# A change to a kernel

A Trainium2 kernel in Tile for eight cores. Each change is traced through the code before it is run; then its result is given, and at the end why.

## The inputs

From the reference program:

~~~python
kernel_name = 'mk_adj_preln_d1_adj_r2_6f2ef9'
~~~

The reference program's inputs, by name, type and shape, before any split over the cores:

~~~text
x: bfloat16 [16, 512, 384]
adj: bfloat16 [16, 512, 512]
L0_gnn_Wl: bfloat16 [2, 384, 384]
L0_gnn_bl: bfloat16 [2, 384]
L0_gnn_Ws: bfloat16 [2, 384, 384]
L0_gnn_bs: bfloat16 [2, 384]
L0_gnn_Wr: bfloat16 [2, 384, 384]
L0_gnn_br: bfloat16 [2, 384]
L0_gnn_ln_w: bfloat16 [2, 384]
L0_gnn_ln_b: bfloat16 [2, 384]
~~~

## The kernel

This version passes the check below.

~~~python
import contextlib
from concourse import bass, mybir
from concourse.libnrt import (
    PhysicalAddress,
    get_dma_mask_from_physical,
    logical_to_physical_core_id,
)
BF = mybir.dt.bfloat16
F32 = mybir.dt.float32
AF = mybir.ActivationFunctionType
OP = mybir.AluOpType
AX = mybir.AxisListType
S = 512
D = 384
NT = 4
NE = 3
W = 386
SCALE = float(D) ** -0.5
PT_DVE = {(0, 1): (1, 3), (1, 0): (1, 3)}
HT_DVE = {0: (1,), 1: (1,)}
BIAS_DVE = {}
def input_shard_spec():
    dp = (("core_a", "core_b", "hbm"), None, None)
    return {"x": dp, "adj": dp}
def kernel(tc, ins, outs):
    nc = tc.nc
    x, adj, out = ins["x"], ins["adj"], outs[0]
    groups = [list(range(8))]
    pieces = [(0, 0, 2), (0, 2, 2), (1, 0, 1), (1, 1, 1), (1, 2, 1), (1, 3, 1)]
    with (
        tc.tile_pool(name="const", bufs=1) as cp,
        tc.tile_pool(name="work", bufs=3) as wp,
        tc.tile_pool(name="small", bufs=8) as sp,
        tc.tile_pool(name="psum", bufs=2, space=bass.MemoryType.PSUM) as pp,
    ):
        x_sb = [cp.tile([128, NT, D], BF, name=f"x{b}") for b in range(2)]
        adj_sb = [cp.tile([128, NT, S], BF, name=f"adj{b}") for b in range(2)]
        wT = {(k, l): cp.tile([128, NE, D], BF, name=f"wT{k}{l}") for k in "lsr" for l in range(2)}
        bias = {k: cp.tile([128, 2, D], BF, name=f"bias{k}") for k in "lsr"}
        gb = cp.tile([128, 2, D], BF, name="gb")
        gbT_raw = cp.tile([128, 2, NE], BF, name="gbTr")
        gbT = cp.tile([128, 2, NE], F32, name="gbT")
        proj = {(k, b): cp.tile([128, NT, W], BF, name=f"proj{k}{b}") for k in "lsr" for b in range(2)}
        mine = {pc: cp.tile([128, pc[2], D], BF, name=f"mine{i}") for i, pc in enumerate(pieces)}
        recv = [cp.tile([128, 8, pc[2], D], BF, name=f"recv{i}") for i, pc in enumerate(pieces)]
        ident = cp.tile([128, 128], BF, name="ident")
        mul = cp.tile([128, 2, 128], BF, name="mul")
        warm = cp.tile([128, S], BF, name="warm")
        bx = [cp.tile([128, NT, D], BF, name=f"bx{b}") for b in range(2)]
        c5 = cp.tile([128, 1], F32, name="c5")
        def load_x(b):
            nc.sync.dma_start(out=x_sb[b][:], in_=x[b].rearrange("(t p) e -> p t e", p=128))
        def load_adj(b):
            nc.sync.dma_start(out=adj_sb[b][:], in_=adj[b].rearrange("(t p) e -> p t e", p=128))
        def load_w(k, l):
            src = ins[f"L0_gnn_W{k}"]
            nc.sync.dma_start_transpose(out=wT[k, l][:], in_=src[l])
        def load_gb(j):
            nc.sync.dma_start(out=gb[:, j], in_=ins[f"L0_gnn_ln_{'wb'[j]}"][1].partition_broadcast(128))
        def load_bias(l):
            for k in "lrs":
                nc.sync.dma_start(out=bias[k][:, l], in_=ins[f"L0_gnn_b{k}"][l].partition_broadcast(128))
        for t in range(NT):
            nc.sync.dma_start(out=x_sb[0][:, t], in_=x[0, t * 128 : (t + 1) * 128])
        load_w("l", 0)
        load_w("r", 0)
        load_w("s", 0)
        load_adj(0)
        load_gb(1)
        load_bias(0)
        load_x(1)
        load_adj(1)
        for j, n in enumerate("wb"):
            v = ins[f"L0_gnn_ln_{n}"]
            nc.sync.dma_start(
                out=gbT_raw[:, j], in_=v[0].rearrange("(c p) -> p c", p=128), allow_slow_non_contiguous=True
            )
        for k in "lrs":
            load_w(k, 1)
        load_bias(1)
        load_gb(0)
        nc.scalar.preload_act_table_set("natural_log_exp_and_others")
        nc.vector.memset(c5[:], 1e-5)
        nc.vector.memset(warm[:], 0.0)
        nc.gpsimd.memset(ident[:], 0.0)
        nc.gpsimd.affine_select(
            out=ident[:], in_=ident[:], compare_op=OP.not_equal, fill=1.0, base=0,
            pattern=[[-1, 128]], channel_multiplier=1,
        )
        nc.gpsimd.memset(mul[:], 1.0)
        nc.gpsimd.affine_select(
            out=mul[:, 0], in_=mul[:, 0], compare_op=OP.is_gt, fill=0.0, base=0,
            pattern=[[-1, 128]], channel_multiplier=1,
        )
        nc.gpsimd.affine_select(
            out=mul[:, 1], in_=mul[:, 1], compare_op=OP.is_gt, fill=0.0, base=0,
            pattern=[[1, 128]], channel_multiplier=-1,
        )
        for b in range(2):
            for k in "lr":
                nc.gpsimd.memset(proj[k, b][:, :, D : D + 1], 1.0)
        nc.gpsimd.tensor_copy(gbT[:], gbT_raw[:])
        last_pool = [None]
        def small(name, n=1):
            return sp.tile([128, n], F32, name=name, tag=name)
        def new_hT(b):
            return wp.tile([128, NE, S], BF, name="hT", tag=f"hT{b}", bufs=2)
        def prologue(b):
            hT = new_hT(b)
            scales = []
            for t in range(NT):
                st = sp.tile([128, 6], F32, name="st", tag="st")
                nc.vector.bn_stats(st[:], x_sb[b][:, t])
                mv = small("mv", 2)
                nc.vector.bn_aggr(mv[:], st[:])
                rs = small("rs")
                nc.scalar.activation(rs[:], mv[:, 1:2], AF.Ln, bias=c5[:])
                nc.scalar.activation(rs[:], rs[:], AF.Exp, scale=-0.5)
                scales.append((mv, rs))
            for t, (mv, rs) in enumerate(scales):
                n = wp.tile([128, D], BF, name="n", tag="n", bufs=8)
                nc.vector.tensor_scalar(n[:], x_sb[b][:, t], mv[:, 0:1], rs[:], op0=OP.subtract, op1=OP.mult)
                tp = pp.tile([128, NT, 128], BF, name="tp", tag="tp")
                for et in range(NE):
                    nc.tensor.transpose(tp[:, et], n[:, et * 128 : (et + 1) * 128], ident[:])
                dst = hT[:, :, t * 128 : (t + 1) * 128]
                if t % 2:
                    nc.scalar.activation(dst, tp[:, :NE], AF.Relu)
                else:
                    nc.vector.tensor_scalar_max(dst, tp[:, :NE], 0.0)
            hTs[b] = hT
        def layer(l, b, after=None, last=False):
            hT = hTs[b]
            PTs, ULs = [], []
            Z4 = sp.tile([128, NT], F32, name="Z4", tag="Z4")
            d4 = sp.tile([128, NT], F32, name="d4", tag="d4")
            S4 = sp.tile([128, NT], F32, name="S4", tag="S4")
            a4 = sp.tile([128, NT], F32, name="a4", tag="a4")
            m4 = sp.tile([128, NT], F32, name="m4", tag="m4")
            z4 = sp.tile([128, NT], F32, name="z4", tag="z4")
            e4 = sp.tile([128, NT], F32, name="e4", tag="e4")
            q4 = sp.tile([128, NT], F32, name="q4", tag="q4")
            for t in range(NT):
                u = pp.tile([128, S], F32, name="u", tag="u")
                for et in range(NE):
                    nc.tensor.matmul(
                        u[:], hT[:, et, t * 128 : (t + 1) * 128], hT[:, et], start=et == 0, stop=et == NE - 1
                    )
                mx = small("mx")
                nc.vector.reduce_max(mx[:], u[:], axis=AX.X)
                nm = small("nm")
                nc.vector.tensor_scalar_mul(nm[:], mx[:], -SCALE)
                E = wp.tile([128, S], BF, name="E", tag="E")
                nc.scalar.activation(E[:], u[:], AF.Exp, bias=nm[:], scale=SCALE, accum_out=Z4[:, t : t + 1])
                P = wp.tile([128, S], BF, name="P", tag="P", bufs=4)
                nc.vector.tensor_tensor(P[:], E[:], adj_sb[b][:, t], op=OP.mult)
                tp = pp.tile([128, NT, 128], BF, name="tp", tag="tp")
                others = [j for j in range(NT) if j != t]
                for i, j in enumerate(others + [t]):
                    nc.tensor.transpose(tp[:, i], P[:, j * 128 : (j + 1) * 128], ident[:])
                PT = wp.tile([128, NE, 128], BF, name="PT", tag="PT", bufs=8)
                if t in PT_DVE.get((l, b), ()):
                    nc.vector.tensor_copy(PT[:], tp[:, :NE])
                else:
                    nc.scalar.copy(PT[:], tp[:, :NE])
                UL = wp.tile([128, 2, 128], BF, name="UL", tag="UL", bufs=8)
                nc.vector.tensor_tensor(
                    UL[:], tp[:, NE].unsqueeze(1).broadcast_to([128, 2, 128]), mul[:], op=OP.mult
                )
                junk = wp.tile([128, 128], BF, name="junk", tag="junk")
                nc.vector.scalar_tensor_tensor(
                    junk[:], P[:, t * 128 : (t + 1) * 128], 1.0, ident[:], op0=OP.mult, op1=OP.mult,
                    accum_out=d4[:, t : t + 1],
                )
                if last:
                    nc.vector.scalar_tensor_tensor(
                        z4[:, t : t + 1], Z4[:, t : t + 1], 1e-10, d4[:, t : t + 1], op0=OP.mult, op1=OP.add
                    )
                PTs.append({j: PT[:, i] for i, j in enumerate(others)})
                ULs.append(UL)
            yield
            def project(k, j):
                ps = pp.tile([128, D], F32, name="pj", tag="pj")
                for dt in range(NE):
                    nc.tensor.matmul(
                        ps[:], hT[:, dt, j * 128 : (j + 1) * 128], wT[k, l][:, dt],
                        start=dt == 0, stop=dt == NE - 1,
                    )
                dst = proj[k, b][:, j, :D]
                if (k, j) in BIAS_DVE.get((l, b), ()):
                    nc.vector.tensor_tensor(dst, ps[:], bias[k][:, l], op=OP.add)
                else:
                    nc.scalar.copy(dst, ps[:])
                    last_pool[0] = nc.gpsimd.tensor_tensor(dst, dst, bias[k][:, l], op=OP.add)
            if not last:
                nc.vector.scalar_tensor_tensor(z4[:], Z4[:], 1e-10, d4[:], op0=OP.mult, op1=OP.add)
            nts = []
            c4 = wp.tile([128, NT, D], BF, name="c4", tag="c4", bufs=2)
            for j in range(NT):
                project("l", j)
            for j in range(2):
                project("r", j)
                project("s", j)
            def context(t):
                if 1 <= t < NT - 1:
                    project("r", t + 1)
                    project("s", t + 1)
                cx = pp.tile([128, D + 1], F32, name="cx", tag="cx")
                mms = [(PTs[t][j], proj["l" if j > t else "r", b][:, j, : D + 1]) for j in range(NT) if j != t]
                mms.append((ULs[t][:, 0], proj["l", b][:, t, : D + 1]))
                mms.append((ULs[t][:, 1], proj["r", b][:, t, : D + 1]))
                for i, (lt, rh) in enumerate(mms):
                    nc.tensor.matmul(cx[:], lt, rh, start=i == 0, stop=i == len(mms) - 1)
                hp = tc.high_priority() if last else contextlib.nullcontext()
                hp.__enter__()
                nc.vector.scalar_tensor_tensor(
                    c4[:, t], proj["s", b][:, t, :D], d4[:, t : t + 1], cx[:, :D],
                    op0=OP.mult, op1=OP.add, accum_out=a4[:, t : t + 1],
                )
                nc.vector.tensor_scalar_mul(m4[:, t : t + 1], a4[:, t : t + 1], -1.0 / D)
                nc.vector.tensor_tensor(S4[:, t : t + 1], cx[:, D : D + 1], z4[:, t : t + 1], op=OP.add)
                if last:
                    nc.vector.scalar_tensor_tensor(
                        e4[:, t : t + 1], S4[:, t : t + 1], 1e-12, S4[:, t : t + 1], op0=OP.mult, op1=OP.mult
                    )
                sq = wp.tile([128, D], BF, name="sq", tag="sq")
                nc.scalar.activation(
                    sq[:], c4[:, t], AF.Square, bias=m4[:, t : t + 1], accum_out=q4[:, t : t + 1]
                )
                hp.__exit__(None, None, None)
            def finish(t0, gn):
                g = slice(t0, t0 + gn)
                e = small(f"e{gn}", gn)
                if gn == 1:
                    e = e4[:, g]
                else:
                    nc.vector.scalar_tensor_tensor(e[:], S4[:, g], 1e-12, S4[:, g], op0=OP.mult, op1=OP.mult)
                rs = small(f"rs{gn}", gn)
                if gn == 1:
                    nc.scalar.activation(rs[:], q4[:, g], AF.Ln, bias=e, scale=1.0 / D)
                else:
                    nc.vector.scalar_tensor_tensor(e[:], q4[:, g], 1.0 / D, e[:], op0=OP.mult, op1=OP.add)
                    nc.scalar.activation(rs[:], e[:], AF.Ln)
                nc.scalar.activation(rs[:], rs[:], AF.Exp, scale=-0.5)
                for t in range(t0, t0 + gn):
                    n = wp.tile([128, D], BF, name="n", tag="n", bufs=8)
                    nc.vector.tensor_scalar(
                        n[:], c4[:, t], m4[:, t : t + 1], rs[:, t - t0 : t - t0 + 1], op0=OP.add, op1=OP.mult
                    )
                    if l == 0:
                        nts.append(n)
                    else:
                        pc = next(p for p in pieces if p[0] == b and p[1] <= t < p[1] + p[2])
                        nc.vector.tensor_tensor(n[:], n[:], gb[:, 0], op=OP.mult)
                        nc.vector.tensor_tensor(n[:], n[:], bx[b][:, t], op=OP.add)
                        nc.vector.tensor_tensor(mine[pc][:, t - pc[1]], n[:], x_sb[b][:, t], op=OP.max)
                if after is not None:
                    after(t0)
            if last:
                context(0)
                for t in range(1, NT):
                    context(t)
                    with tc.high_priority():
                        finish(t - 1, 1)
                with tc.high_priority():
                    finish(NT - 1, 1)
                return
            for t0 in (0, 2):
                context(t0)
                context(t0 + 1)
                yield
                finish(t0, 2)
                yield
            if l == 1:
                return
            out_hT = hTs[b] = new_hT(b)
            for et in range(NE):
                tp = pp.tile([128, NT, 128], BF, name="tp", tag="tp")
                for t in range(NT):
                    nc.tensor.transpose(tp[:, t], nts[t][:, et * 128 : (et + 1) * 128], ident[:])
                dst = out_hT[:, et].rearrange("p (a c) -> p a c", a=NT)
                if et in HT_DVE[b]:
                    nc.vector.tensor_scalar(
                        dst, tp[:], gbT[:, 0, et : et + 1], gbT[:, 1, et : et + 1], op0=OP.mult, op1=OP.add
                    )
                    nc.vector.tensor_scalar_max(dst, dst, 0.0)
                else:
                    nc.scalar.activation(
                        dst, tp[:], AF.Relu, bias=gbT[:, 1, et : et + 1], scale=gbT[:, 0, et : et + 1]
                    )
        ov = out.rearrange("(r two) (t p) e -> two t p r e", two=2, p=128)
        transfers = []
        for i in range(len(pieces)):
            transfers.append((i, 1, 4, 0, 128))
            if i < len(pieces) - 1:
                transfers.append((i, 4, 8, 0, 128))
            else:
                transfers += [(i, 4, 8, 0, 64), (i, 4, 8, 64, 128)]
        def exchange(cc, todo):
            for arm in tc.SwitchCoreId([mybir.EngineType.Pool, mybir.EngineType.SP]):
                rank = arm.logical % 8
                base = arm.logical - rank
                phys = [logical_to_physical_core_id(base + r, arm.node_id_4, trn_type="TRN2") for r in range(8)]
                masks = [get_dma_mask_from_physical(phys[r], phys[0]) for r in range(8)]
                moves = [(k, m) for k, m in enumerate(transfers) if m[0] in todo]
                if rank == 0:
                    cc.wait_entry_barrier(synchronizes=[recv[i][:] for i in todo])
                    own = set()
                    for k, (i, r0, r1, p0, p1) in moves:
                        b, t0, nt = pc = pieces[i]
                        if i not in own:
                            own.add(i)
                            for t in range(nt):
                                nc.sync.dma_start(out=ov[b, t0 + t, :, 0], in_=mine[pc][:, t])
                        n = sum(bin(m).count("1") for m in masks[r0:r1])
                        cc.wait_inc(cc.sems[k], n, acquire=[recv[i][p0:p1, r0:r1]])
                        for t in range(nt):
                            nc.sync.dma_start(out=ov[b, t0 + t, p0:p1, r0:r1], in_=recv[i][p0:p1, r0:r1, t])
                else:
                    pa = PhysicalAddress.from_phys(phys[0], node_id=arm.node_id_4)
                    for k, (i, r0, r1, p0, p1) in moves:
                        if r0 <= rank < r1:
                            cc.remote_dma(
                                recv[i][p0:p1, rank], mine[pieces[i]][p0:p1], remote_sem=cc.sems[k],
                                pid=pa.pnc, routing_id=pa.rid, dma_engine_mask=masks[rank],
                            )
        for i in range(10):
            u = pp.tile([128, S], F32, name="u", tag="u")
            nc.tensor.matmul(u[:], warm[:, :128], warm[:], start=True, stop=True)
        def residual(b):
            for t in range(NT):
                nc.gpsimd.tensor_tensor(bx[b][:, t], x_sb[b][:, t], gb[:, 1], op=OP.add)
        hTs = {}
        def run(gen, steps=None):
            n = 0
            while steps is None or n < steps:
                n += 1
                if next(gen, "end") == "end":
                    return
        prologue(0)
        residual(0)
        prologue(1)
        run(layer(0, 0))
        with tc.issue_after(last_pool[0].ins):
            residual(1)
        run(layer(0, 1))
        with tc.collective(
            replica_groups=groups, shared_outs=[r[:] for r in recv], sems=len(transfers)
        ) as cc:
            la = layer(1, 0, after=lambda t0: exchange(cc, [t0 // 2]))
            lb = layer(1, 1, last=True)
            run(la)
            run(lb)
            exchange(cc, [2, 3, 4, 5])
~~~

## The check

Each version is built for the chip and then run in the instruction-level simulator with its race detector on. The run must end, and the outputs must be finite and agree with the reference within bounds. A version can fail by a data race, a semaphore race, a deadlock, NaN or inf, wrong values, a read of memory that it has not written, or a refusal by the build. The simulator fills memory that was never written with NaN and refuses most reads of bytes that still belong to an earlier tile. Tile gives a tile its slot at its first write; tiles of one tag take their slots in the order in which the code first writes them, while other ready work may be reordered; a deadlock over slots is found when the kernel is built.

## Change 1, to the kernel above

~~~diff
--- before.py
+++ after.py
@@ -16,6 +16,7 @@
 NE = 3
 W = 386
 SCALE = float(D) ** -0.5
+P_DMA = ((0, 0), (0, 1))
 PT_DVE = {(0, 1): (1, 3), (1, 0): (1, 3)}
 HT_DVE = {0: (1,), 1: (1,)}
 BIAS_DVE = {}
@@ -120,15 +121,29 @@
             for t, (mv, rs) in enumerate(scales):
                 n = wp.tile([128, D], BF, name="n", tag="n", bufs=8)
                 nc.vector.tensor_scalar(n[:], x_sb[b][:, t], mv[:, 0:1], rs[:], op0=OP.subtract, op1=OP.mult)
+                dst = hT[:, :, t * 128 : (t + 1) * 128]
+                if b == 1:
+                    nc.vector.tensor_scalar_max(n[:], n[:], 0.0)
+                    nc.sync.dma_start_transpose(out=dst, in_=n[:])
+                    continue
                 tp = pp.tile([128, NT, 128], BF, name="tp", tag="tp")
                 for et in range(NE):
                     nc.tensor.transpose(tp[:, et], n[:, et * 128 : (et + 1) * 128], ident[:])
-                dst = hT[:, :, t * 128 : (t + 1) * 128]
                 if t % 2:
                     nc.scalar.activation(dst, tp[:, :NE], AF.Relu)
                 else:
                     nc.vector.tensor_scalar_max(dst, tp[:, :NE], 0.0)
             hTs[b] = hT
+        def transpose_p(l, b, t, P, others):
+            tp = pp.tile([128, NT, 128], BF, name="tp", tag="tp")
+            for i, j in enumerate(others + [t]):
+                nc.tensor.transpose(tp[:, i], P[:, j * 128 : (j + 1) * 128], ident[:])
+            PT = wp.tile([128, NE, 128], BF, name="PT", tag="PT", bufs=8)
+            if t in PT_DVE.get((l, b), ()):
+                nc.vector.tensor_copy(PT[:], tp[:, :NE])
+            else:
+                nc.scalar.copy(PT[:], tp[:, :NE])
+            return {j: PT[:, i] for i, j in enumerate(others)}, tp[:, NE]
         def layer(l, b, after=None, last=False):
             hT = hTs[b]
             PTs, ULs = [], []
@@ -154,18 +169,17 @@
                 nc.scalar.activation(E[:], u[:], AF.Exp, bias=nm[:], scale=SCALE, accum_out=Z4[:, t : t + 1])
                 P = wp.tile([128, S], BF, name="P", tag="P", bufs=4)
                 nc.vector.tensor_tensor(P[:], E[:], adj_sb[b][:, t], op=OP.mult)
-                tp = pp.tile([128, NT, 128], BF, name="tp", tag="tp")
                 others = [j for j in range(NT) if j != t]
-                for i, j in enumerate(others + [t]):
-                    nc.tensor.transpose(tp[:, i], P[:, j * 128 : (j + 1) * 128], ident[:])
-                PT = wp.tile([128, NE, 128], BF, name="PT", tag="PT", bufs=8)
-                if t in PT_DVE.get((l, b), ()):
-                    nc.vector.tensor_copy(PT[:], tp[:, :NE])
-                else:
-                    nc.scalar.copy(PT[:], tp[:, :NE])
+                if (l, b) in P_DMA:
+                    PD = wp.tile([128, NT, 128], BF, name="PD", tag="PD", bufs=8)
+                    nc.sync.dma_start_transpose(out=PD[:], in_=P[:])
+                    ptv = {j: PD[:, j] for j in others}
+                    diag = PD[:, t]
+                else:
+                    ptv, diag = transpose_p(l, b, t, P, others)
                 UL = wp.tile([128, 2, 128], BF, name="UL", tag="UL", bufs=8)
                 nc.vector.tensor_tensor(
-                    UL[:], tp[:, NE].unsqueeze(1).broadcast_to([128, 2, 128]), mul[:], op=OP.mult
+                    UL[:], diag.unsqueeze(1).broadcast_to([128, 2, 128]), mul[:], op=OP.mult
                 )
                 junk = wp.tile([128, 128], BF, name="junk", tag="junk")
                 nc.vector.scalar_tensor_tensor(
@@ -176,7 +190,7 @@
                     nc.vector.scalar_tensor_tensor(
                         z4[:, t : t + 1], Z4[:, t : t + 1], 1e-10, d4[:, t : t + 1], op0=OP.mult, op1=OP.add
                     )
-                PTs.append({j: PT[:, i] for i, j in enumerate(others)})
+                PTs.append(ptv)
                 ULs.append(UL)
             yield
             def project(k, j):
@@ -248,7 +262,9 @@
                         n[:], c4[:, t], m4[:, t : t + 1], rs[:, t - t0 : t - t0 + 1], op0=OP.add, op1=OP.mult
                     )
                     if l == 0:
-                        nts.append(n)
+                        if b not in raws:
+                            raws[b] = wp.tile([128, NE, S], BF, name="raw", tag="raw", bufs=2)
+                        nc.sync.dma_start_transpose(out=raws[b][:, :, t * 128 : (t + 1) * 128], in_=n[:])
                     else:
                         pc = next(p for p in pieces if p[0] == b and p[1] <= t < p[1] + p[2])
                         nc.vector.tensor_tensor(n[:], n[:], gb[:, 0], op=OP.mult)
@@ -274,19 +290,18 @@
             if l == 1:
                 return
             out_hT = hTs[b] = new_hT(b)
+            raw = raws.pop(b)
             for et in range(NE):
-                tp = pp.tile([128, NT, 128], BF, name="tp", tag="tp")
-                for t in range(NT):
-                    nc.tensor.transpose(tp[:, t], nts[t][:, et * 128 : (et + 1) * 128], ident[:])
+                tp = raw[:, et].rearrange("p (a c) -> p a c", a=NT)
                 dst = out_hT[:, et].rearrange("p (a c) -> p a c", a=NT)
                 if et in HT_DVE[b]:
                     nc.vector.tensor_scalar(
-                        dst, tp[:], gbT[:, 0, et : et + 1], gbT[:, 1, et : et + 1], op0=OP.mult, op1=OP.add
+                        dst, tp, gbT[:, 0, et : et + 1], gbT[:, 1, et : et + 1], op0=OP.mult, op1=OP.add
                     )
                     nc.vector.tensor_scalar_max(dst, dst, 0.0)
                 else:
                     nc.scalar.activation(
-                        dst, tp[:], AF.Relu, bias=gbT[:, 1, et : et + 1], scale=gbT[:, 0, et : et + 1]
+                        dst, tp, AF.Relu, bias=gbT[:, 1, et : et + 1], scale=gbT[:, 0, et : et + 1]
                     )
         ov = out.rearrange("(r two) (t p) e -> two t p r e", two=2, p=128)
         transfers = []
@@ -331,6 +346,7 @@
             for t in range(NT):
                 nc.gpsimd.tensor_tensor(bx[b][:, t], x_sb[b][:, t], gb[:, 1], op=OP.add)
         hTs = {}
+        raws = {}
         def run(gen, steps=None):
             n = 0
             while steps is None or n < steps:
~~~

### Trace

1. Hunks in order.
 - `P_DMA = ((0, 0), (0, 1))` is a new constant, holding (l, b) pairs.
 - `prologue`: for `b == 1`, `n` gets relu in place and then `nc.sync.dma_start_transpose` into a slice of `hT1`; no `tp` is used.
 - `transpose_p` holds the old TensorE path: tag `tp` in PSUM, tag `PT` in SBUF.
 - `layer`: for layer 0 the P transpose goes by DMA into a new tag `PD` (8 slots of [128, 4, 128] bf16); `UL` reads `diag`.
 - `PTs.append(ptv)` replaces the dict built from `PT`.
 - `finish`: for `l == 0`, `n` is transposed by DMA into tag `raw` (2 slots of [128, 3, 512] bf16) through the dict `raws`.
 - The tail of layer 0 reads `raw[:, et]` in place of the PSUM `tp`.
 - `raws = {}` is created beside `hTs`.

2. Names. `raws` is assigned before `prologue(0)` and before any `run`, so the closures find it. `raws[b]` is created in `finish(0, 2)` on t=0, kept for t=1 and for t=2, 3 in `finish(2, 2)`, then popped once. The `yield` between them does not matter, because `run(layer(0, 0))` ends before `run(layer(0, 1))` starts. `nts` is left empty and nobody reads it. `last_pool[0]` is still set by `project`, which is unchanged.

3. Does the DMA transpose give the layout that the readers want? The passing call `dma_start_transpose(out=wT[k, l][:], in_=src[l])` takes [384, 384] into [128, 3, 384], and `project` uses `wT[k, l][:, dt]` as the right operand with contraction rows dt*128+p. So out[p, c, r] = in[r, c*128+p].
 - Prologue: n is [128, 384] and dst is [128, 3, 128], so dst[p, c, r] = n[r, c*128+p]. The old path put transpose(n[:, et block]) at `tp[:, et]`, which is the same map.
 - P: [128, 512] into [128, 4, 128], so PD[p, j, r] = P[r, j*128+p]. At t=0, others = [1, 2, 3] and ptv[1] = `PD[:, 1]`; at t=2, others = [0, 1, 3]; at t=3, `PD[:, 3]` is the diagonal. The old code had block j at position i and stored it under key j. The values under each key agree.
 - raw: the slice t*128..t*128+128 of block et holds n_t's block et transposed. `raw[:, et].rearrange("p (a c) -> p a c", a=NT)` gives [p, t, r], the old `tp[:, t]`.

4. Is relu before the transpose the same? `tensor_scalar_max(n, n, 0.0)` is elementwise and n is already bf16, so relu commutes with the move. The affine of gbT is applied after the move in layer 0 in both versions. Values match to the bit, apart from engine choice of relu.

5. Legality of the transposes. The Trainium skill's DMA page asks for HWDGE, a 2-byte dtype, a partition count that is a multiple of 16, an SBUF destination and 32-byte alignment. The issuer is `nc.sync`, the dtype is bf16, there are 128 partitions, and the outputs lie in SBUF. Offsets: t*128*2 = 256t bytes in hT and raw, with row steps of 1024 bytes; PD slots of 1024 bytes. All are multiples of 32. The source in SBUF is new, since the old calls read DRAM; the page names no source restriction, and its DMA overview speaks of SBUF↔SBUF xbar transpose. The strided destination (128 elements of each 512-element block) is also new. Its innermost run is contiguous and dim 0 is the partition, so no later dim steps partitions. Whether the builder has a further check on the destination's middle step is not in the printed lines.

6. Operands of the changed compute instructions. `UL` now reads `PD[:, t].unsqueeze(1).broadcast_to(...)` and `mul`, both in SBUF and starting at partition 0, so the different-quadrant hang does not arise. The ScalarE activation and VectorE tensor_scalar of the tail read bf16 SBUF with fp32 [128, 1] scalars `gbT`; both are ordinary. TensorE takes `PD[:, j]` as stationary [128, 128] bf16 with rows contiguous. In the else branch `tp[:, NE]` is returned as a view, and `UL` reads it before the next `tp` reuse as tracked by tile access.

7. Who writes before each read? hT1: four DMAs write slices 0..511 of all 3 blocks; `layer(0, 1)` reads `hT[:, et]`, all 512 columns. All are covered. raw: four DMAs of 128 columns each cover 512; the loop over et reads all. PD: one DMA writes all 4 blocks. Tile tracks DMA writes as accesses and puts the semaphore waits on readers, TensorE included. The in-place relu of n precedes its DMA by the same tracking, and an n slot is released only after the DMA that reads it.

8. Slots. `n` has 8: prologue takes 4+4, layer 0 takes 4 per b, and nothing holds them past their DMA. `P` has 4: P is freed by its DMA and by `junk`. `PD` has 8: layer(0, 0) takes four, the last of them held until `context(3)`, and layer(0, 1) takes the other four, so the ninth request never comes. `UL` has 8 as before; `PT` is now asked for only in layer 1, 8 in all. `raw` has 2, one per b. `hT1` has 2: the prologue tile and `out_hT`. Is there a cycle through SP? Its queue carries the input loads first, which depend on no compute; the transposes depend only on earlier compute that needs those loads. Output DMAs come in `exchange`, after. No cycle.

9. Space. Growth is 8*1024 + 2*3072 = 14336 bytes. Const is about 116100 bytes (recv 49152, proj 18528, wT 13824 the largest), work was 45056 and is now 59392; the small tiles add a few KiB with padding. About 180 KB against roughly 208 KiB, over 25 KiB free.

10. Several transposes in flight. The Trainium skill's DMA page warns of silent corruption for two descriptor streams. Every transpose here, weight loads included, is issued from `nc.sync`, one stream, and Tile serializes transposes across streams anyway.

11. Transposes beside remote writes. The skill's hang page describes a hang if a core's transposes overlap remote writes. Could rank 0 still transpose while a peer's `remote_dma` arrives? The new transposes belong to layer 0 only: `P_DMA` has no l=1 and `finish` branches on `l == 0`. They stand before `tc.collective`, and Tile orders transposes against remote-DMA sends. On rank 0 the receive side depends on the entry barrier, whose placement is not printed. Even an early arrival there does not form a cycle: rank 0 sends no data, while on a sender the data depends on its own layer 1, which needs its layer-0 transposes of that b. For pieces of b=0 the layer (0, 1) transposes might be unfinished on a sender, but senders receive no data writes, and the tracked order covers sends. This closes for cycles of data writes.

12. Weighing. Layout, coverage, slots, space and operand rules all close. The riskiest new access is the strided DMA transpose from SBUF into `hT[:, :, t * 128 : (t + 1) * 128]` and `raw`; its alignment and the index map of step 3 close it. The residue is a builder rule on such a transpose that is not printed, then the transpose against collective traffic. The forecast is a pass.

Verdict before the run: it passes the check (chance of passing: 77 in 100).

### Result

The version passed the check.

## Why change 1 passed

A near version failed with a data race:

~~~text
   bass_rust.RaceCondition: Serialization hazard on a cycle of cores: each core sends the next a remote DMA, all can be in flight at once, and on each core one crossbar transpose can be in flight together with the DMA that arrives and the one it sends.
   core 0 > core 1: I-771 (complete once core 1's semaphore $255 >= 14); core 1's transpose I-812 (complete once core 1's semaphore $121 >= 96)
   core 1 > core 0: I-771 (complete once core 0's semaphore $255 >= 14); core 0's transpose I-812 (complete once core 0's semaphore $121 >= 96)
~~~

From that version to this one:

~~~diff
--- before.py
+++ after.py
@@ -17,5 +17,5 @@
 W = 386
 SCALE = float(D) ** -0.5
-P_DMA = ((0, 0), (0, 1), (1, 0))
+P_DMA = ((0, 0), (0, 1))
 PT_DVE = {(0, 1): (1, 3), (1, 0): (1, 3)}
 HT_DVE = {0: (1,), 1: (1,)}
~~~

The easiest place to break is a crossbar transpose in flight beside remote writes between cores. The Trainium skill's hang page counts a write that only raises a semaphore, and for a cycle of cores needs, on each core of the cycle, a transpose in flight with both the arriving write and the one sent.

Here every DMA transpose is issued before `with tc.collective(`: the weight loads, those of `prologue(1)`, and those of `run(layer(0, 0))` and `run(layer(0, 1))`. Inside the collective, layer 1 meets `P_DMA = ((0, 0), (0, 1))`, which has no layer-1 pair, so `ptv, diag = transpose_p(l, b, t, P, others)` uses TensorE. The `finish` transpose stands under `if l == 0:`. Tile serializes transposes against remote sends, so a core's sends follow its transposes. An early arrival from a peer then closes no cycle.

The near version added `(1, 0)`. That put four `nc.sync.dma_start_transpose(out=PD[:], in_=P[:])` inside the collective. Its message pairs I-771, sent by core 0 to core 1 and back, with transpose I-812 on each. I-812 is likely one of those four, and I-771 likely the collective's ready signal, since core 0, rank 0 in the code, issues no `remote_dma`. A sender does not see its write complete: the message places completion at the receiver's semaphore.

On a chip. No chip run of this version is shown, and a pass in the simulator leaves that open.

The trace in hindsight. Step 11 decided it: it placed the transposes before `tc.collective` and cited the order against sends. Part of its reasoning is false. "does not form a cycle: rank 0 sends no data" is no protection, because semaphore-only writes count and the near run has core 0 sending I-771 to core 1. "The new transposes belong to layer 0 only" omits the four in `prologue(1)`, which also precede the collective. The close "for cycles of data writes" left signals unchecked. "the entry barrier, whose placement is not printed" is false too: `cc.wait_entry_barrier(` is printed in `exchange` under `if rank == 0:`, and what the code does not print is where the collective issues its ready signals. The pass settles step 5's doubt on the builder accepting the strided destinations. The space figures recount correctly: 116104 bytes of const and 59392 of work.

To carry over. When transposes move from TensorE to the DMA crossbar in a multi-core kernel, check that none is issued inside the collective, and count its semaphore-only signals as remote writes, also on a core that sends no data.
